# A change to a kernel

A Trainium2 kernel in raw Bass. Each change is traced through the code before it is run; then its result is given, and at the end why.

## The inputs

The reference program's inputs, by name, type and shape:

~~~text
L0_attn_x: float32 [16, 512, 128]
L0_attn_basis: float32 [128, 128]
L0_attn_q_coeffs: float32 [32, 128]
L0_attn_k_coeffs: float32 [32, 128]
L0_attn_v_coeffs: float32 [32, 128]
L0_attn_o_coeffs: float32 [32, 128]
L0_attn_decay_logit: float32 []
L0_attn_out_scale: float32 []
L0_ffn_router_w: float32 [128, 4]
L0_ffn_router_b: float32 [4]
L0_ffn_load_balancer: float32 [4]
L0_ffn_sw_w1: float32 [128, 512]
L0_ffn_sw_w3: float32 [128, 512]
L0_ffn_sw_w2: float32 [512, 128]
L0_ffn_me_eq_w: float32 [128, 128]
L0_ffn_me_eq_b: float32 [128]
L0_ffn_me_wv: float32 [128, 128]
L0_ffn_me_bv: float32 [128]
L0_ffn_me_wo: float32 [128, 128]
L0_ffn_me_bo: float32 [128]
L0_ffn_me_c1w: float32 [128, 256]
L0_ffn_me_c1b: float32 [256]
L0_ffn_me_c2w: float32 [256, 128]
L0_ffn_me_c2b: float32 [128]
L0_ffn_ce_syn_w: float32 [128, 128]
L0_ffn_ce_syn_b: float32 [128]
L0_ffn_ce_wv: float32 [128, 128]
L0_ffn_ce_bv: float32 [128]
L0_ffn_ce_wo: float32 [128, 128]
L0_ffn_ce_bo: float32 [128]
L0_ffn_ce_n1g: float32 [128]
L0_ffn_ce_n1b: float32 [128]
L0_ffn_ce_f1w: float32 [128, 256]
L0_ffn_ce_f1b: float32 [256]
L0_ffn_ce_f2w: float32 [256, 128]
L0_ffn_ce_f2b: float32 [128]
L0_ffn_ce_n2g: float32 [128]
L0_ffn_ce_n2b: float32 [128]
L0_ffn_ce_gen_w: float32 [128, 128]
L0_ffn_ce_gen_b: float32 [128]
L0_ffn_ml_w1: float32 [128, 512]
L0_ffn_ml_b1: float32 [512]
L0_ffn_ml_w2: float32 [512, 128]
L0_ffn_ml_b2: float32 [128]
~~~

## The kernel

This version passes the check below. Parts that the changes do not touch are left out, as marked.

~~~python
from contextlib import ExitStack
import concourse.bass as bass
from concourse import mybir
F32 = mybir.dt.float32
F32R = mybir.dt.float32r
I32 = mybir.dt.int32
ALU = mybir.AluOpType
ACT = mybir.ActivationFunctionType
AX = mybir.AxisListType
P = 128
GROUPS = 16
T = 512
NT = T // P
PAIRS = GROUPS // 2
C = 32
E = 4
I = 512
EPS = 1e-5
DMA_INC = 16
# ... lines 20 to 38 left out
        "n2g", "n2b", "ml_b10", "ml_b11", "ml_b12", "ml_b13", "ml_b2"]
ROWS = {"gen_b": (0, P), "router_b": (P, E), "balancer": (P + E, E), "decay_logit": (P + 2 * E, 1),
        "out_scale": (P + 2 * E + 1, 1), "me_c2b": (P + 2 * E + 2, P)}
RCOLS = 2 * (P + E + 1)
SPLIT, _at = {}, 0
for _name, _width in (("w1", I), ("w3", I), ("ml", I), ("f1", 2 * P), ("f2", 2 * P), ("w2", I), ("me", 2 * P), ("qk", 4 * C)):
    SPLIT[_name] = _at
    _at += _width
# ... lines 47 to 53 stand in the diff
BEHIND = NT - 1
SWAPS = P // B
ZEROTH = BEHIND * P - 1
DIAGONALS = ZEROTH + 1 + 2 * P
UNITS = ["tok0", "tok1", "tok2", "tok3", "a0", "b0", "c0", "c1", "c2", "c3", "st", "sc",
         "a1", "b1", "f1_0", "f1_1", "a2", "b2", "a3", "b3", "e3", "f2", "m0", "m1"]
NU = len(UNITS)
BANKS = 4
assert 2 * NU % BANKS == 0
class Group:
    def __init__(self, pair, off):
        self.pair, self.off = pair, off
        self.par = off % 2
    def next(self):
        return Group(self.pair, self.off + 1)
    def prev(self):
        return Group(self.pair, self.off - 1)
    def count(self, per, n):
        return self.pair * (2 * per) + (self.off * per + n)
    def half(self, per, n):
# ... lines 74 to 76 left out
    def bank(self, unit):
        return (NU * self.off + UNITS.index(unit)) % BANKS
# ... lines 79 to 82 left out
def wait(eng, sem, value):
    if not isinstance(value, int) or value > 0:
        eng.wait_ge(sem, value)
def build(nc: bass.Bass, x: bass.AP, weights: bass.AP, vecs: bass.AP, rows: bass.AP, out: bass.AP):
    with ExitStack() as ctx:
        def sb(name, shape, dt=F32):
            return ctx.enter_context(nc.sbuf_tensor(name, shape, dt))
        def sem(name):
            return ctx.enter_context(nc.semaphore(name))
# ... lines 92 to 99 left out
        ident = sb("ident", [P, P])
# ... lines 101 to 107 left out
        nhalf = sb("nhalf", [P, NT])
# ... lines 109 to 116 left out
        OUT = [sb(f"OUT{k}", [P, NT, P]) for k in range(2)]
# ... lines 118 to 128 left out
        Q = sb("Q", [3 * C, T], F32R)
        K = sb("K", [3 * C, T], F32R)
        coef_r = sb("coef_r", [P, NT])
        th = sb("th", [P, NT, T])
        hid = {e: sb(f"hid{e}", [P, k, T]) for e, k in ((0, 4), (3, 4), (1, 2), (2, 2))}
        hidh = sb("hidh", [P, 2, T], F32R)
        hidl = sb("hidl", [P, 2, T], F32R)
        hid3h = sb("hid3h", [P, 4, T], F32R)
# ... lines 137 to 146 stand in the diff
        u = sb("u", [P, T])
        stats = {k: sb(f"stats_{k}", [P, NT, 6]) for k in "xcu"}
        mv = {k: sb(f"mv_{k}", [P, NT, 2]) for k in "xcu"}
        negmean = {k: sb(f"negmean_{k}", [P, NT]) for k in "xc"}
        veps = {k: sb(f"veps_{k}", [P, NT]) for k in "xcu"}
        rstd = {k: sb(f"rstd_{k}", [P, NT]) for k in "xcu"}
        more = sb("more", [P, NT, E, E])
        lean = sb("lean", [P, NT, E])
        tlean = sb("tlean", [P, NT, E])
        half = sb("half", [P, NT, E])
        coef = [sb(f"coef{k}", [P, NT, E]) for k in range(2)]
        oT = sb("oT", [C, P])
        back = sb("back", [NT * C, T])
        backh, backl = (sb(name, [NT * C, T], F32R) for name in ("backh", "backl"))
        me_x1, me_x2 = (sb(name, [P, P + 1]) for name in ("me_x1", "me_x2"))
        ce_x1 = sb("ce_x1", [P, P])
# ... lines 163 to 174 stand in the diff
        vec_loaded = sem("vec_loaded")
        row_loaded = sem("row_loaded")
        bias_rows_loaded = sem("bias_rows_loaded")
        ce_linked = sem("ce_linked")
        fold_high = sem("fold_high")
        x_loaded = [sem(f"x_loaded{k}") for k in range(2)]
        out_stored = [sem(f"out_stored{k}") for k in range(2)]
        pool_const = sem("pool_const")
# ... lines 183 to 194 left out
        released = [sem(f"released{b}") for b in range(BANKS)]
# ... lines 196 to 201 left out
        e3_kept = sem("e3_kept")
# ... lines 203 to 219 left out
        h2_ready = sem("h2_ready")
        h2_high = sem("h2_high")
        h2_low = sem("h2_low")
        lean_ready = sem("lean_ready")
        tlean_ready = sem("tlean_ready")
        th_ready = sem("th_ready")
        att_ready = sem("att_ready")
        att_added = sem("att_added")
# ... lines 228 to 234 stand in the diff
        route_step = sem("route_step")
        hid3_high = sem("hid3_high")
        hid3_low = sem("hid3_low")
        e3_swapped = sem("e3_swapped")
# ... lines 239 to 248 stand in the diff
        def w(name, first=0, width=None):
            at, full = COL[name]
            return W[:, at + first:at + first + (full if width is None else width)]
        def vec(name):
            n = VECS.index(name)
            return VEC[:, n:n + 1]
        def row(name):
            at, width = ROWS[name]
            return ROW[:, at:at + width]
        ALL = [S[0], S[1], S[2], S[3], EX[0], EX[1], ATT]
# ... lines 259 to 263 left out
        bank_of = [n % len(ALL) if n < len(FIRST) else ALL.index(EX[SETUP_EX[MM[n]]]) for n in range(len(MM))]
# ... lines 265 to 279 left out
        def _(sp):
            def load_x(g):
                sp.dma_start(X[g.par][:, :, :], x[g.index()].rearrange("(t p) h -> p t h", p=P)) \
                    .then_inc(x_loaded[g.par], DMA_INC)
            load_x(Group(0, 0))
            for n, (a, b) in enumerate(SPAN):
                sp.dma_start(W[:, a:b], weights[:, a:b]).then_inc(w_loaded[n], DMA_INC)
            load_x(Group(0, 1))
            for name in ("gen_b", "me_c2b"):
                at, width = ROWS[name]
                sp.dma_start(row(name), rows[0:1, at:at + width].broadcast_to([P, width])) \
                    .then_inc(bias_rows_loaded, DMA_INC)
            sp.wait_ge(decay_step, DECAY_STEPS)
            diagonals = falling[:, :]
            source, start = diagonals.tensor, diagonals.offset + ZEROTH
            sp.dma_start(depth[:, :], bass.AP(source, start, [diagonals.ap[0], [-1, P], [1, 2]])) \
                .then_inc(depth_loaded, DMA_INC)
            sp.dma_start(mask[:, :], bass.AP(source, start + 1, [diagonals.ap[0], [-1, P], [1, P]])) \
                .then_inc(mask_loaded, DMA_INC)
            for n in range(BEHIND):
                sp.dma_start(reach[n * C:(n + 1) * C, :], bass.AP(source, start - (P - 1) - n * P,
                                                                  [diagonals.ap[0], [0, C], [1, BEHIND * P]])) \
                    .then_inc(mask_loaded, DMA_INC)
            def swap_back(dst, way, done):
                for j in range(SWAPS):
                    sp.dma_start(dst[j * B:(j + 1) * B, :, :].rearrange("p t (i q) -> p t i q", q=B),
                                 bass.AP(way.tensor, way.offset + j * B, [[T, B], [P, NT], [B * T, P // B], [1, B]])) \
                        .then_inc(done, DMA_INC)
            def swap_x(g):
                sp.wait_ge(x_normed, g.count(NT, NT))
# ... lines 310 to 340 stand in the diff
                    sp.wait_ge(last_mixed, (n + 1) * half)
                    sp.dma_start(out[g.index()].rearrange("(t p) h -> p t h", p=P)[:, n * half:(n + 1) * half, :],
                                 OUT[g.par][:, n * half:(n + 1) * half, :]).then_inc(out_stored[g.par], DMA_INC)
            turns(sp, turn, last_store)
            for k in range(2):
                sp.wait_ge(out_stored[k], DMA_INC * (PAIRS + k))
        @block.gpsimd
        def _(pool):
# ... lines 349 to 353 left out
            const(pool.memset(nhalf[:, :], -0.5))
            const(pool.memset(minus1[:, :], -1.0))
            const(pool.memset(eps4[:, :], EPS))
            const(pool.memset(ident[:, :], 0.0))
            const(pool.memset(back[:, :], 0.0))
            const(pool.affine_select(out=ident[:, :], in_=ident[:, :], compare_op=ALU.not_equal, fill=1.0, base=0,
                                     pattern=[[-1, P]], channel_multiplier=1))
            const(pool.tensor_scalar(center[:, :], ident[:, :], 1.0, -1.0 / P, ALU.mult, ALU.add))
# ... lines 362 to 364 left out
            def root(k):
                pool.tensor_tensor(veps[k][:, :], mv[k][:, :, 1], eps4[:, :], ALU.add)
                pool.tensor_tensor(negmean[k][:, :], mv[k][:, :, 0], minus1[:, :], ALU.mult)
                pool.drain()
                return pool.tensor_tensor(rstd[k][:, :], veps[k][:, :], nhalf[:, :], ALU.pow)
            def norm(k, src, dst, done):
                root(k)
                pool.drain()
                for t in range(NT):
                    pool.tensor_scalar(dst[:, t, :], src[:, t, 0:P], negmean[k][:, t:t + 1], rstd[k][:, t:t + 1],
                                       ALU.add, ALU.mult).then_inc(done, 1)
            def norm_x(g):
                pool.wait_ge(x_stats, g.count(1, 1))
                norm("x", X[g.par], xn, x_normed)
            pool.wait_ge(x_stats, 1)
            root("x").then_inc(first_root, 1)
            def low_weights(splits):
                for n in splits:
                    first_col, name, width = WEIGHT_SPLITS[n]
                    pool.wait_ge(split_high, n + 1)
                    src = w(name, 0, width)
                    cols = slice(first_col, first_col + width)
                    pool.tensor_tensor(WL[:, cols], src, WH[:, cols], ALU.subtract).then_inc(split_low, 1)
            pool.wait_ge(x_normed, NT)
            low_weights(range(FIRST_SPLITS))
            def turn(g, first, last):
                pool.wait_ge(c_stats, g.count(1, 1))
                norm("c", pl, n1, c_normed)
# ... lines 393 to 400 stand in the diff
                        .then_inc(hid3_low, 1)
                pool.wait_ge(hid_high, g.count(1, 1))
# ... lines 403 to 417 stand in the diff
                pool.tensor_tensor(bias2[:, :, :], gen_bias[:, :].unsqueeze(1).broadcast_to(wide),
                                   coef[g.par][:, :, 2:3].broadcast_to(wide), ALU.mult)
                pool.drain()
                pool.tensor_tensor(bias1[:, :, :], bias1[:, :, :], bias2[:, :, :], ALU.add)
                pool.drain()
                ins = pool.tensor_tensor(OUT[g.par][:, :, :], OUT[g.par][:, :, :], bias1[:, :, :], ALU.add)
                ins.then_inc(biases_added, 1)
            def root_u(g):
# ... lines 426 to 432 stand in the diff
            small = slice(P, P + 2 * E + 2)
            act.dma_start(ROW[:, small], rows[0:1, small].broadcast_to([P, 2 * E + 2])).then_inc(row_loaded, DMA_INC)
            act.dma_start(VEC[:, :], vecs).then_inc(vec_loaded, DMA_INC)
            act.wait_ge(row_loaded, DMA_INC)
            act.activation(table_pick[:, :], row("decay_logit"), ACT.Gelu)
            act.activation(decay[:, :], row("decay_logit"), ACT.Tanh, scale=0.5).then_inc(decay_tanh, 1)
            def take_x(g):
                act.wait_ge(x_turned, g.count(1, 1))
                act.copy(xh[g.par][:, :], TR[:, :]).then_inc(x_high, 1)
            def high_weights(n):
                first_col, name, width = WEIGHT_SPLITS[n]
                act.wait_ge(w_loaded[LOAD_OF[name]], DMA_INC)
                src = w(name, 0, width)
                act.copy(WH[:, first_col:first_col + width], src).then_inc(split_high, 1)
            act.wait_ge(vec_loaded, DMA_INC)
            act.wait_ge(w_loaded[LOAD_OF["ce_x0"]], DMA_INC)
# ... lines 449 to 473 left out
            act.wait_ge(w_loaded[LOAD_OF["gen_w"]], DMA_INC)
            act.mul(gen_s[:, :], w("gen_w"), vec("n2g")).then_inc(setup_act, 1)
            act.copy(bcast[:, 1, :], vec("n2b").broadcast_to([P, P])).then_inc(setup_act, 1)
            def turn(g, first, last):
                def unit(name):
                    act.wait_ge(unit_ready, g.count(NU, UNITS.index(name) + 1))
                    return S[g.bank(name)], released[g.bank(name)]
# ... lines 481 to 494 left out
                if first:
                    act.wait_ge(depth_loaded, DMA_INC)
# ... lines 497 to 509 left out
                for j in range(4):
                    act.wait_ge(released[g.bank(f"c{j}")], g.uses_before(f"c{j}") + 1)
                    act.copy(hid3h[:, j, :], hid[3][:, j, :]).then_inc(hid3_high, 1)
                act.wait_ge(found_ready, g.count(1, 1))
                act.copy(foundh[:, :], ATT[:, 0, :]).then_inc(found_taken, 1)
                if first:
                    act.wait_ge(w_loaded[LOAD_OF["sw_w2"]], DMA_INC)
                    act.mul(scaled[:, :], w("sw_w2"), 0.5).then_inc(half_done, 1)
                for j in range(2):
                    f, free = unit(f"f1_{j}")
                    act.activation(hid[2][:, j, :], f[:, :], ACT.Relu, bias=vec(f"f1b{j}")).then_inc(free, 1)
                act.wait_ge(released[g.bank("f1_1")], g.uses_before("f1_1") + 1)
                act.copy(hidh[:, :, :], hid[2][:, :, :]).then_inc(hid_high, 1)
                half_gate(2)
                act.wait_ge(lean_ready, g.count(1, 1))
                act.activation(tlean[:, :, :], lean[:, :, :], ACT.Tanh).then_inc(tlean_ready, 1)
# ... lines 526 to 532 stand in the diff
                    m, free = unit(f"m{j}")
                    act.activation(hid[1][:, j, :], m[:, :], ACT.Gelu, bias=me_b[:, j:j + 1]).then_inc(free, 1)
            turns(act, turn, lambda g: None)
        @block.vector
        def _(dve):
            chain = [0]
            def link(ins):
                chain[0] += 1
                ins.then_inc(setup_dve, 1)
                dve.wait_ge(setup_dve, chain[0])
            def x_moments(g):
                dve.wait_ge(x_loaded[g.par], g.half(DMA_INC, DMA_INC))
                for t in range(NT):
                    dve.bn_stats(stats["x"][:, t, :], X[g.par][:, t, :])
                dve.drain()
# ... lines 548 to 558 left out
            decay_link(dve.tensor_scalar(falling[:, ZEROTH - 1:ZEROTH], decay[0:1, :], 0.5, 0.5, ALU.mult, ALU.add))
            n = 1
            while n < ZEROTH:
# ... lines 562 to 564 left out
                decay_link(dve.tensor_scalar(falling[:, ZEROTH - n - more_powers:ZEROTH - n],
                                             falling[:, ZEROTH - more_powers:ZEROTH],
                                             falling[:, ZEROTH - n:ZEROTH - n + 1], None, ALU.mult))
# ... lines 568 to 577 left out
            dve.tensor_tensor(tokb[:, P:P + E], row("router_b"), row("balancer"), ALU.add)
# ... lines 579 to 588 left out
            for t in range(NT):
                dve.tensor_scalar(xn[:, t, :], X[0][:, t, :], negmean["x"][:, t:t + 1], rstd["x"][:, t:t + 1],
                                  ALU.add, ALU.mult).then_inc(x_normed, 1)
# ... lines 592 to 595 left out
            def x_low(g):
                dve.wait_ge(x_high, g.count(1, 1))
                dve.tensor_tensor(xl[g.par][:, :], TR[:, :], xh[g.par][:, :], ALU.subtract).then_inc(x_split, 1)
# ... lines 599 to 601 left out
            dve.wait_ge(vec_loaded, DMA_INC)
            def found_rest(g):
                dve.wait_ge(found_taken, g.count(1, 1))
                dve.tensor_tensor(foundl[:, :], ATT[:, 0, :], foundh[:, :], ALU.subtract).then_inc(found_low, 1)
            def fold_first():
                dve.wait_ge(w_loaded[LOAD_OF["me_x0"]], DMA_INC)
                product("me1")
                dve.tensor_scalar(me_x1[:, P:P + 1], prod("me1", cols=P + 1)[:, P:P + 1], vec("me_bv"), None, ALU.add)
# ... lines 610 to 612 left out
            def fold_second():
                product("me2")
                dve.tensor_scalar(me_x2[:, P:P + 1], prod("me2", cols=P + 1)[:, P:P + 1], vec("me_bo"), None, ALU.add)
                took(dve.tensor_copy(me_x2[:, 0:P], prod("me2")))
                product("gen_b")
                dve.wait_ge(bias_rows_loaded, 2 * DMA_INC)
                took(dve.tensor_tensor(gen_bias[:, :], prod("gen_b"), row("gen_b"), ALU.add))
            def fold_last():
                me = slice(SPLIT["me"], SPLIT["me"] + 2 * P)
                product("me")
                dve.wait_ge(setup_mm, len(MM))
                link(dve.tensor_copy(WH[:, me], prod("me", cols=2 * P)))
                took(dve.tensor_tensor(WL[:, me], prod("me", cols=2 * P), WH[:, me], ALU.subtract))
# ... lines 626 to 642 stand in the diff
                dve.wait_ge(ex_taken[1], g.count(1, 1))
                for t in range(NT):
                    ins = dve.scalar_tensor_tensor(out=OUT[g.par][:, t, :], in0=EX[EX_BANK[2]][:, t, :],
                                                   scalar=coef_r[:, t:t + 1], in1=OUT[g.par][:, t, :],
                                                   op0=ALU.mult, op1=ALU.add)
                ins.then_inc(ex_taken[2], 1)
            def expert0(g):
# ... lines 650 to 660 stand in the diff
            def last_u_moments():
                dve.wait_ge(u_turned, 1)
# ... lines 663 to 675 stand in the diff
            def turn(g, first, last):
                def unit(name):
                    dve.wait_ge(unit_ready, g.count(NU, UNITS.index(name) + 1))
                    return S[g.bank(name)], released[g.bank(name)]
                def masked_scores():
                    sc, free = unit("sc")
# ... lines 682 to 691 stand in the diff
                rs = [0]
                def route(ins):
                    rs[0] += 1
                    ins.then_inc(route_step, 1)
                    dve.wait_ge(route_step, g.count(ROUTE_STEPS, rs[0]))
                logit = pl[:, :, P:P + E]
                same = TR[:, 0:NT * E * E].rearrange("p (t e f) -> p t e f", t=NT, e=E)
                again, rank, top = (TR[:, (E + n) * NT * E:(E + n + 1) * NT * E].rearrange("p (t e) -> p t e", t=NT)
# ... lines 700 to 703 left out
                for t in range(NT):
                    dve.wait_ge(kv_taken, g.count(NT, t + 1))
                    dve.tensor_tensor(pl[:, t, :], S[g.bank(f"tok{t}")][:, 0:LOGW], tokb[:, :], ALU.add) \
                        .then_inc(released[g.bank(f"tok{t}")], 1)
                for t in range(NT):
                    b = g.bank(f"tok{t}")
                    dve.wait_ge(released[b], g.uses_before(f"tok{t}") + 1)
                    dve.bn_stats(stats["c"][:, t, :], pl[:, t, 0:P])
                dve.drain()
# ... lines 713 to 729 stand in the diff
                    fold_first()
                if not first:
                    expert0(g.prev())
                if first:
                    dve.wait_ge(mask_loaded, (1 + BEHIND) * DMA_INC)
                dve.tensor_tensor(qd[:, :], qk_bank[0:BEHIND * C, 0:BEHIND * P], reach[:, :], ALU.mult) \
                    .then_inc(qd_ready, 1)
                masked_scores()
                dve.wait_ge(h2_high, g.count(1, 1))
                dve.tensor_tensor(h2l[:, :], h2[:, :], h2h[:, :], ALU.subtract).then_inc(h2_low, 1)
                if first:
                    fold_second()
# ... lines 742 to 748 stand in the diff
                route(dve.tensor_tensor(same, other, mine, ALU.is_equal))
                route(dve.tensor_tensor(same, same,
                                        earlier[:, :, :].unsqueeze(1).broadcast_to([P, NT, E, E]), ALU.mult))
                route(dve.tensor_tensor(more[:, :, :, :], other, mine, ALU.is_gt))
                route(dve.tensor_tensor(same, more[:, :, :, :], same, ALU.add))
                if not first:
                    found_rest(g)
                route(dve.tensor_reduce(rank, same, AX.X, ALU.add))
                route(dve.scalar_tensor_tensor(out=top, in0=rank, scalar=1.5, in1=logit,
                                               op0=ALU.is_lt, op1=ALU.mult))
                route(dve.tensor_reduce(topsum, top, AX.X, ALU.add))
# ... lines 760 to 798 stand in the diff
                u_combine(g)
                def zero(t):
                    dve.wait_ge(last_zero, t + 1)
                    dve.scalar_tensor_tensor(out=OUT[g.par][:, t, :], in0=S[t][:, 0:P],
                                             scalar=coef[g.par][:, t, 0:1], in1=OUT[g.par][:, t, :],
                                             op0=ALU.mult, op1=ALU.add).then_inc(last_step, 1)
# ... lines 805 to 824 stand in the diff
                                             op0=ALU.mult, op1=ALU.add).then_inc(last_mixed, 1)
            turns(dve, turn, tail)
        @block.tensor
        def _(pe):
            done = [0]
            def setup(name, n_out, lhsT, rhs=None, rows_=P):
                assert MM[done[0]] == name
# ... lines 832 to 834 left out
                pairs = ((lhsT, rhs),) if rhs is not None else lhsT
# ... lines 836 to 841 left out
            pe.wait_ge(w_loaded[LOAD_OF["ce_x0"]], DMA_INC)
            setup("ce1", P + 1, w("ce_wv"), w("ce_x0"))
            pe.wait_ge(w_loaded[LOAD_OF["basisT"]], DMA_INC)
# ... lines 845 to 848 left out
            setup("ce", P, ((ce_x1[:, :], w("ce_wo")), (w("ce_x0", 0, P), ident[:, :])))
            pe.wait_ge(ce_linked, 3)
            setup("ce_b", P, ((bcast[:, 0, :], w("ce_wo")), (bcast[:, 2, :], ident[:, :])))
            def idle_products(count, cols):
                for _ in range(count):
                    pe.matmul(ATT[:, 0, :][:, 0:cols], ident[:, :], W[:, 0:cols], start=True, stop=True)
            def turn_x(g):
                for t in range(NT):
                    pe.wait_ge(x_normed, g.count(NT, t + 1))
                    ins = pe.transpose(TR[:, t * P:(t + 1) * P], xn[:, t, :], ident[:, :])
# ... lines 859 to 862 left out
            def fold_first():
                pe.wait_ge(w_loaded[LOAD_OF["me_x0"]], DMA_INC)
# ... lines 865 to 870 left out
                setup("gen_b", P, bcast[:, 1, :], w("gen_w"))
            def fold_last():
                after("me2")
                setup("me", 2 * P, me_x2[:, 0:P], w("me_c1w"))
                for j in range(2):
                    ins = pe.matmul(prod("me_b")[:, j:j + 1], w("me_c1w", j * P, P),
                                    me_x2[:, P:P + 1], start=True, stop=True)
# ... lines 878 to 884 stand in the diff
                    for j in range(4):
                        ins = pe.matmul(EX[EX_BANK[0]][:, t, :], hid[0][:, j, t * P:(t + 1) * P],
                                        scaled[:, j * P:(j + 1) * P], start=(j == 0), stop=(j == 3))
                ins.then_inc(ex_ready[0], 1)
            def expert3(g):
                pe.wait_ge(ex_taken[1], g.prev().count(1, 1))
# ... lines 891 to 900 stand in the diff
                    for j in range(2):
                        ins = pe.matmul(EX[EX_BANK[1]][:, t, :], hid[1][:, j, t * P:(t + 1) * P],
# ... lines 903 to 909 stand in the diff
                    ins = pe.matmul(EX[EX_BANK[2]][:, t, :], u[:, t * P:(t + 1) * P], gen_c[:, :],
                                    start=True, stop=True)
# ... lines 912 to 918 stand in the diff
                ins.then_inc(ex_ready[2], 1)
                b = g.bank("b3")
                pe.wait_ge(released[b], g.uses_before("b3") + 1)
                for name in UNITS[-BANKS:]:
                    b = g.bank(name)
                    pe.wait_ge(released[b], g.uses_before(name) + 1)
                for t in range(NT):
                    for j in range(4):
                        ins = pe.matmul(S[t][:, 0:P], hid[0][:, j, t * P:(t + 1) * P],
                                        scaled[:, j * P:(j + 1) * P], start=(j == 0), stop=(j == 3))
# ... lines 929 to 935 stand in the diff
                        pe.wait_ge(u_read, 1)
                    else:
                        pe.wait_ge(last_step, 1)
                    for j in range(2):
                        ins = pe.matmul(LAST1[t], hid[1][:, j, t * P:(t + 1) * P],
                                        w("me_c2w", j * P, P), start=(j == 0), stop=(j == 1))
                    ins.then_inc(last_tile, 1)
            def turn(g, first, last):
                def fill(name):
                    wait(pe, released[g.bank(name)], g.uses_before(name))
                    return S[g.bank(name)]
                def three(name, col, hi, lo):
                    bank = fill(name)
                    wh, wl = WH[:, col:col + P], WL[:, col:col + P]
                    pe.matmul(bank[:, :], wh, hi, start=True, stop=False)
                    pe.matmul(bank[:, :], wh, lo, start=False, stop=False)
                    pe.matmul(bank[:, :], wl, hi, start=False, stop=True).then_inc(unit_ready, 1)
                h, l = xh[g.par][:, :], xl[g.par][:, :]
# ... lines 954 to 957 left out
                for t in range(NT):
                    bank = fill(f"tok{t}")
                    pe.matmul(bank[:, 0:TOKW], h[:, t * P:(t + 1) * P], TH[:, :], start=True, stop=False)
                    pe.matmul(bank[:, 0:TOKW], h[:, t * P:(t + 1) * P], TL[:, :], start=False, stop=False)
                    pe.matmul(bank[:, 0:TOKW], l[:, t * P:(t + 1) * P], TH[:, :], start=False, stop=True) \
# ... lines 963 to 965 left out
                if not first:
                    pe.wait_ge(att_added, g.prev().count(1, 1))
# ... lines 968 to 979 left out
                bank = fill("st")
                for n in range(BEHIND):
                    ins = pe.matmul(bank[n * C:(n + 1) * C, 0:C], kd[:, n, :], kv[:, n + 1, C:2 * C],
                                    start=True, stop=True)
                ins.then_inc(unit_ready, 1)
                for t in range(NT):
                    pe.wait_ge(c_normed, g.count(NT, t + 1))
                    ins = pe.transpose(TR[:, t * P:(t + 1) * P], n1[:, t, :], ident[:, :])
                ins.then_inc(c_turned, 1)
                pe.wait_ge(qk_split, g.count(1, 1))
                bank = fill("sc")
                for s in range(NT):
                    here = slice(s * P, (s + 1) * P)
                    ins = pe.matmul(bank[:, here], K[:, here], Q[:, here], start=True, stop=True)
                ins.then_inc(unit_ready, 1)
                gates(1)
                if not first:
                    expert1(g.prev())
                if not first:
                    expert2(g.prev())
                for name in ("sc", "st"):
                    b = g.bank(name)
                    pe.wait_ge(released[b], g.uses_before(name) + 1)
                pe.wait_ge(qd_ready, g.count(1, 1))
                for t in range(NT):
                    ins = pe.matmul(ATT[t * C:(t + 1) * C, 0, :], kv[:, t, C:2 * C], pr[:, t, :],
                                    start=True, stop=(t == NT - 1))
                for t in range(BEHIND):
                    ins = pe.matmul(ATT[t * C:(t + 1) * C, 0, :], state[:, :], qd[:, t * P:(t + 1) * P],
# ... lines 1009 to 1038 left out
                bank = fill("f2")
                for j in range(2):
                    pe.wait_ge(hid_low, g.count(2, j + 1))
                    wh, wl = (m[:, SPLIT["f2"] + j * P:SPLIT["f2"] + (j + 1) * P] for m in (WH, WL))
                    pe.matmul(bank[:, :], wh, hidh[:, j, :], start=(j == 0), stop=False)
                    pe.matmul(bank[:, :], wh, hidl[:, j, :], start=False, stop=False)
                    ins = pe.matmul(bank[:, :], wl, hidh[:, j, :], start=False, stop=(j == 1))
# ... lines 1046 to 1050 left out
                if not last:
                    if first:
                        pe.wait_ge(half_done, 1)
                        pe.wait_ge(setup_took, len(TAKEN))
                    expert0(g)
                if last:
                    b = g.bank("f2")
                    pe.wait_ge(released[b], g.uses_before("f2") + 1)
                    pe.wait_ge(att_added, g.count(1, 1))
                    for t in range(NT):
                        ins = pe.transpose(ATT[:, t, :], u[:, t * P:(t + 1) * P], ident[:, :])
# ... lines 1062 to 1068 stand in the diff
IDLE_BEHIND = 3
POOL_CONSTS = 11
ACT_SETUP = 4
def kernel(**inputs):
    import numpy as np
    import concourse.bacc as bacc
    from concourse.bass_utils import run_bass_kernel_spmd
    a = {k[7:] if k.startswith("L0_ffn_") else k: np.asarray(v) for k, v in inputs.items()}
# ... lines 1077 to 1115 left out
~~~

## The check

Each version is built for the chip and then run in the instruction-level simulator with its race detector on. The run must end, and the outputs must be finite and agree with the reference within bounds. A version can fail by a data race, a semaphore race, a deadlock, NaN or inf, wrong values, a read of memory that it has not written, or a refusal by the build. The simulator fills memory that was never written with NaN and refuses most reads of bytes that still belong to an earlier tile.

## Change 1, to the kernel above

~~~diff
--- before.py
+++ after.py
@@ -47,7 +47,7 @@
 SCOLS = _at
 WEIGHT_SPLITS = [(SPLIT["w1"], "sw_w1", 2 * I), (SPLIT["ml"], "ml_w1", I + 2 * P), (SPLIT["f2"], "f2w", 2 * P + I)]
 FIRST_SPLITS = 2
-EX_BANK = {3: 0, 0: 1, 2: 1, 1: 0}
+EX_BANK = {0: 0, 1: 0, 2: 1, 3: 1}
 LOGW = P + E
 TOKW = LOGW + 2 * C
 B = 32
@@ -137,10 +137,8 @@
         hid3l = sb("hid3l", [P, 4, T], F32R)
         e3T = sb("e3T", [P, NT, P])
         e3b = sb("e3b", [P, NT, P])
-        e3t = sb("e3t", [P, NT, P])
         ub = sb("ub", [P, NT, P])
         ut = sb("ut", [P, NT, P])
-        bias1, bias2 = (sb(name, [P, NT, P]) for name in ("bias1", "bias2"))
         h2 = sb("h2", [P, T])
         h2h = sb("h2h", [P, T], F32R)
         h2l = sb("h2l", [P, T], F32R)
@@ -163,12 +161,14 @@
         gen_s = sb("gen_s", [P, P])
         bcast = sb("bcast", [P, 3, P])
         pr = sb("pr", [P, NT, P])
+        bias1, bias2 = (sb(name, [P, NT, P]) for name in ("bias1", "bias2"))
         gate = sb("gate", [P, 4, T])
         S = [ctx.enter_context(nc.psum_tensor(f"S{b}", [P, T], F32)) for b in range(BANKS)]
         TR = ctx.enter_context(nc.psum_tensor("TR", [P, T], F32))
         EX = [ctx.enter_context(nc.psum_tensor(f"EX{b}", [P, NT, P], F32)) for b in range(2)]
         ATT = ctx.enter_context(nc.psum_tensor("ATT", [P, NT, P], F32))
-        LAST1 = [EX[EX_BANK[0]][:, 0, :], EX[EX_BANK[3]][:, 0, :], ATT[:, 0, :], S[0][:, 0:P]]
+        LAST3 = EX_BANK[0]
+        LAST1 = [EX[EX_BANK[3]][:, 0, :], EX[EX_BANK[0]][:, 0, :], ATT[:, 0, :], S[0][:, 0:P]]
         qk_bank = ATT[:, :, :].rearrange("p t n -> p (t n)")
         turning = [nc.dram_tensor(f"turning{n}", (P, NT, P), F32, kind="Internal").ap() for n in range(3)]
         w_loaded = [sem(f"w_loaded{n}") for n in range(len(LOADS))]
@@ -228,7 +228,7 @@
         hid_high = sem("hid_high")
         hid_low = sem("hid_low")
         u_stats = sem("u_stats")
-        u_rstd = sem("u_rstd")
+        u_scaled = sem("u_scaled")
         ex_ready = [sem(f"ex_ready{e}") for e in range(E)]
         ex_taken = [sem(f"ex_taken{e}") for e in range(E)]
         biases_added = sem("biases_added")
@@ -239,10 +239,10 @@
         u_kept = sem("u_kept")
         u_swapped = sem("u_swapped")
         u_whole = sem("u_whole")
-        u_scaled = sem("u_scaled")
         u_turned = sem("u_turned")
         u_read = sem("u_read")
         last_tile = sem("last_tile")
+        last_e3 = sem("last_e3")
         last_zero = sem("last_zero")
         last_step = sem("last_step")
         last_mixed = sem("last_mixed")
@@ -310,31 +310,34 @@
                 sp.dma_start(turning[0], xn[:, :, :]).then_inc(x_kept, DMA_INC)
                 sp.wait_ge(x_kept, g.prev().count(DMA_INC, DMA_INC))
                 swap_back(xb, turning[0], x_swapped)
-            def swap_e3_and_u(g):
+            def keep_e3_and_u(g):
                 b = g.bank("e3")
                 sp.wait_ge(released[b], g.uses_before("e3") + 1)
                 sp.dma_start(turning[1], e3T[:, :, :]).then_inc(e3_kept, DMA_INC)
                 b = g.bank("f2")
                 sp.wait_ge(released[b], g.uses_before("f2") + 1)
                 sp.dma_start(turning[2], u[:, :].rearrange("p (t n) -> p t n", t=NT)).then_inc(u_kept, DMA_INC)
+            def swap_e3_and_u(g):
+                sp.wait_ge(e3_kept, g.count(DMA_INC, DMA_INC))
+                swap_back(e3b, turning[1], e3_swapped)
                 sp.wait_ge(u_kept, g.count(DMA_INC, DMA_INC))
                 swap_back(ub, turning[2], u_swapped)
-                sp.wait_ge(e3_kept, g.count(DMA_INC, DMA_INC))
-                swap_back(e3b, turning[1], e3_swapped)
             def store(g):
                 sp.wait_ge(ex_taken[3], g.count(1, 1))
                 sp.dma_start(out[g.index()].rearrange("(t p) h -> p t h", p=P), OUT[g.par][:, :, :]) \
                     .then_inc(out_stored[g.par], DMA_INC)
             def turn(g, first, last):
-                if not first:
-                    swap_e3_and_u(g.prev())
                 if not last:
                     swap_x(g.next())
                 if two_more(g):
                     sp.wait_ge(att_added, g.count(1, 1))
                     load_x(Group(g.pair, g.off + 2))
+                if not last:
+                    keep_e3_and_u(g)
                 if not first:
                     store(g.prev())
+                if not last:
+                    swap_e3_and_u(g)
             def last_store(g):
                 half = NT // 2
                 for n in range(2):
@@ -393,8 +396,6 @@
                 if first:
                     low_weights(range(FIRST_SPLITS, len(WEIGHT_SPLITS)))
                     norm_x(g.next())
-                if not first:
-                    root_u(g.prev())
                 for j in range(4):
                     pool.wait_ge(hid3_high, g.count(4, j + 1))
                     pool.tensor_tensor(hid3l[:, j, :], hid[3][:, j, :], hid3h[:, j, :], ALU.subtract) \
@@ -403,15 +404,24 @@
                 for j in range(2):
                     pool.tensor_tensor(hidl[:, j, :], hid[2][:, j, :], hidh[:, j, :], ALU.subtract) \
                         .then_inc(hid_low, 1)
+                weigh(g)
+                if not first:
+                    root_u(g.prev())
                 add_biases(g, first)
                 if two_more(g):
                     norm_x(Group(g.pair, g.off + 2))
+            def weigh(g):
+                pool.wait_ge(tlean_ready, g.count(1, 1))
+                pool.wait_ge(route_step, g.count(ROUTE_STEPS, ROUTE_STEPS))
+                pool.tensor_tensor(tlean[:, :, :], tlean[:, :, :], half[:, :, :], ALU.mult)
+                pool.drain()
+                pool.tensor_tensor(coef[g.par][:, :, :], tlean[:, :, :], half[:, :, :], ALU.add)
+                pool.drain()
             def add_biases(g, first):
                 if first:
                     pool.wait_ge(bias_rows_loaded, 2 * DMA_INC)
                     pool.wait_ge(setup_took, TAKEN.index("gen_b") + 1)
                 pool.wait_ge(att_added, g.count(1, 1))
-                pool.wait_ge(route_step, g.count(ROUTE_STEPS, ROUTE_STEPS))
                 wide = [P, NT, P]
                 pool.tensor_tensor(bias1[:, :, :], row("me_c2b").unsqueeze(1).broadcast_to(wide),
                                    coef[g.par][:, :, 1:2].broadcast_to(wide), ALU.mult)
@@ -426,7 +436,9 @@
                 pool.wait_ge(u_stats, g.count(1, 1))
                 pool.tensor_tensor(veps["u"][:, :], mv["u"][:, :, 1], eps4[:, :], ALU.add)
                 pool.drain()
-                pool.tensor_tensor(rstd["u"][:, :], veps["u"][:, :], nhalf[:, :], ALU.pow).then_inc(u_rstd, 1)
+                pool.tensor_tensor(rstd["u"][:, :], veps["u"][:, :], nhalf[:, :], ALU.pow)
+                pool.drain()
+                pool.tensor_tensor(coef_r[:, :], coef[g.par][:, :, 2], rstd["u"][:, :], ALU.mult).then_inc(u_scaled, 1)
             turns(pool, turn, root_u)
         @block.scalar
         def _(act):
@@ -526,7 +538,7 @@
                 half_gate(3)
                 if not last:
                     take_x(g.next())
-                wait(act, ex_ready[3], g.count(1, 0))
+                wait(act, e3_kept, g.count(DMA_INC, 0))
                 e3, free = unit("e3")
                 act.activation(e3T[:, :, :].rearrange("p t n -> p (t n)"), e3[:, :], ACT.Identity, bias=vec("ml_b2")).then_inc(free, 1)
                 for j in range(2):
@@ -626,17 +638,17 @@
                 product("me_b")
                 took(dve.tensor_tensor(me_b[:, :], prod("me_b", cols=2),
                                        VEC[:, VECS.index("me_c1b0"):VECS.index("me_c1b0") + 2], ALU.add))
-            def mix(g, e, added, count=None, src=None):
-                dve.wait_ge(ex_ready[e], g.count(1, 1))
-                dve.wait_ge(added, g.count(1, 1) if count is None else count)
-                for t in range(NT):
-                    ins = dve.scalar_tensor_tensor(out=OUT[g.par][:, t, :], in0=(src or EX[EX_BANK[e]])[:, t, :],
+            def mix(g, e, added, bank=None, ready=None):
+                if ready is None:
+                    dve.wait_ge(ex_ready[e], g.count(1, 1))
+                else:
+                    dve.wait_ge(ready, 1)
+                dve.wait_ge(added, g.count(1, 1))
+                for t in range(NT):
+                    ins = dve.scalar_tensor_tensor(out=OUT[g.par][:, t, :], in0=EX[EX_BANK[e] if bank is None else bank][:, t, :],
                                                    scalar=coef[g.par][:, t, e:e + 1], in1=OUT[g.par][:, t, :],
                                                    op0=ALU.mult, op1=ALU.add)
                 ins.then_inc(ex_taken[e], 1)
-            def expert2_coefs(g):
-                dve.wait_ge(u_rstd, g.count(1, 1))
-                dve.tensor_tensor(coef_r[:, :], coef[g.par][:, :, 2], rstd["u"][:, :], ALU.mult).then_inc(u_scaled, 1)
             def expert2(g):
                 dve.wait_ge(u_scaled, g.count(1, 1))
                 dve.wait_ge(ex_ready[2], g.count(1, 1))
@@ -650,11 +662,10 @@
                 mix(g, 0, biases_added)
             def expert1(g):
                 mix(g, 1, ex_taken[0])
-            def u_turn(g):
+            def u_moments(g):
                 dve.wait_ge(u_swapped, g.count(SWAPS * DMA_INC, SWAPS * DMA_INC))
                 dve.transpose(ut[:, :, :].rearrange("p t n -> p (t n)"), ub[:, :, :].rearrange("p t n -> p (t n)")) \
                     .then_inc(u_whole, 1)
-            def u_moments(g):
                 dve.wait_ge(u_whole, g.count(1, 1))
                 for t in range(NT):
                     dve.bn_stats(stats["u"][:, t, :], ut[:, t, :])
@@ -663,13 +674,19 @@
                 for t in range(NT):
                     ins = dve.bn_stats(stats["u"][:, t, :], ATT[:, t, :])
                 ins.then_inc(u_read, 1)
+            def sum_expert3(g):
+                dve.wait_ge(e3_swapped, g.count(SWAPS * DMA_INC, SWAPS * DMA_INC))
+                dve.wait_ge(ex_taken[2], g.count(1, 1))
+                dve.transpose(EX[EX_BANK[3]][:, :, :].rearrange("p t n -> p (t n)"),
+                              e3b[:, :, :].rearrange("p t n -> p (t n)")).then_inc(ex_ready[3], 1)
+                mix(g, 3, ex_taken[2])
             def u_combine(g):
                 dve.drain()
                 for t in range(NT):
                     ins = dve.bn_aggr(mv["u"][:, t, :], stats["u"][:, t, :])
                 ins.then_inc(u_stats, 1)
             def turn_next(g):
-                dve.wait_ge(route_step, g.count(ROUTE_STEPS, ROUTE_STEPS - 1))
+                dve.wait_ge(route_step, g.count(ROUTE_STEPS, ROUTE_STEPS))
                 dve.wait_ge(h2_ready, g.count(1, 1))
                 dve.wait_ge(x_swapped, g.count(SWAPS * DMA_INC, SWAPS * DMA_INC))
                 dve.transpose(TR[:, :], xb[:, :, :].rearrange("p t n -> p (t n)")).then_inc(x_turned, 1)
@@ -682,10 +699,15 @@
                     dve.tensor_tensor(pr[:, :, :], sc[:, :].rearrange("p (s t) -> p s t", s=NT),
                                       mask[:, :].unsqueeze(1).broadcast_to([P, NT, P]), ALU.mult).then_inc(free, 1)
                 def silu(j):
+                    swish(j)
+                    times(j)
+                def swish(j):
                     dve.wait_ge(th_ready, g.count(4, j + 1))
                     a, a_free = S[g.bank(f"a{j}")], released[g.bank(f"a{j}")]
                     dve.scalar_tensor_tensor(out=gate[:, j, :], in0=th[:, j, :], scalar=1.0, in1=a[:, :],
                                              op0=ALU.add, op1=ALU.mult).then_inc(a_free, 1)
+                def times(j):
+                    a_free = released[g.bank(f"a{j}")]
                     b, b_free = unit(f"b{j}")
                     dve.wait_ge(a_free, g.uses_before(f"a{j}") + 1)
                     dve.tensor_tensor(hid[0][:, j, :], gate[:, j, :], b[:, :], ALU.mult).then_inc(b_free, 1)
@@ -713,17 +735,15 @@
                 for t in range(NT):
                     ins = dve.bn_aggr(mv["c"][:, t, :], stats["c"][:, t, :])
                 ins.then_inc(c_stats, 1)
+                if not first:
+                    silu(0)
                 dve.wait_ge(qk_high, g.count(2, 1))
                 dve.tensor_tensor(Q[C:2 * C, :], qk_bank[C:2 * C, :], Q[C:2 * C, :], ALU.subtract)
-                silu(0)
-                if not first:
-                    u_turn(g.prev())
+                if first:
+                    silu(0)
                 dve.wait_ge(qk_high, g.count(2, 2))
                 dve.tensor_tensor(K[2 * C:3 * C, :], qk_bank[3 * C:4 * C, :], K[C:2 * C, :], ALU.subtract) \
                     .then_inc(qk_split, 1)
-                if not first:
-                    u_moments(g.prev())
-                    u_combine(g.prev())
                 if first:
                     x_moments(g.next())
                 if first:
@@ -742,7 +762,6 @@
                 silu(1)
                 if not first:
                     expert1(g.prev())
-                    expert2_coefs(g.prev())
                 if first:
                     found_rest(g)
                 route(dve.tensor_copy(again, logit))
@@ -760,39 +779,35 @@
                 dve.scalar_tensor_tensor(out=lean[:, :, :], in0=topsum.unsqueeze(2).broadcast_to([P, NT, E]),
                                          scalar=-0.5, in1=logit, op0=ALU.mult, op1=ALU.add).then_inc(lean_ready, 1)
                 route(dve.tensor_scalar(half[:, :, :], rank, 1.5, 0.5, ALU.is_lt, ALU.mult))
-                if not first:
-                    expert2(g.prev())
                 wait(dve, out_stored[g.par], g.half(DMA_INC, 0))
                 dve.wait_ge(att_ready, g.count(1, 1))
                 dve.tensor_tensor(OUT[g.par][:, :, :], ATT[:, :, :], X[g.par][:, :, :], ALU.add) \
                     .then_inc(att_added, 1)
-                silu(2)
+                swish(2)
+                if not first:
+                    u_moments(g.prev())
+                    u_combine(g.prev())
+                times(2)
                 if first:
                     fold_last()
                 silu(3)
+                if not last:
+                    turn_next(g)
                 if not first and not last:
-                    turn_next(g)
-                if not first:
-                    wait(dve, ex_taken[3], g.prev().count(1, 0))
-                    dve.wait_ge(e3_swapped, g.prev().count(SWAPS * DMA_INC, SWAPS * DMA_INC))
-                    dve.transpose(e3t[:, :, :].rearrange("p t n -> p (t n)"), e3b[:, :, :].rearrange("p t n -> p (t n)")) \
-                        .then_inc(ex_ready[3], 1)
-                if first:
-                    turn_next(g)
-                if not first:
-                    mix(g.prev(), 3, ex_taken[2], src=e3t)
-                dve.wait_ge(tlean_ready, g.count(1, 1))
-                route(dve.scalar_tensor_tensor(out=coef[g.par][:, :, :], in0=tlean[:, :, :], scalar=1.0,
-                                               in1=half[:, :, :], op0=ALU.add, op1=ALU.mult))
+                    expert2(g.prev())
                 f2, free = unit("f2")
                 dve.scalar_tensor_tensor(out=u[:, :], in0=f2[:, :], scalar=vec("f2b"), in1=h2[:, :],
                                          op0=ALU.add, op1=ALU.add).then_inc(free, 1)
                 if not last:
                     x_low(g.next())
+                if last:
+                    expert2(g.prev())
                 if two_more(g):
                     x_moments(Group(g.pair, g.off + 2))
+                if not first:
+                    sum_expert3(g.prev())
                 if last:
-                    mix(g, 3, biases_added)
+                    mix(g, 3, biases_added, LAST3, last_e3)
                 assert rs[0] == ROUTE_STEPS
             def tail(g):
                 last_u_moments()
@@ -805,20 +820,19 @@
                 dve.wait_ge(ex_taken[3], g.count(1, 1))
                 zero(0)
                 zero(1)
-                dve.wait_ge(u_rstd, g.count(1, 1))
-                dve.tensor_tensor(coef_r[:, :], coef[g.par][:, :, 2], rstd["u"][:, :], ALU.mult).then_inc(last_step, 1)
+                dve.wait_ge(u_scaled, g.count(1, 1))
                 dve.wait_ge(ex_ready[2], g.count(1, 1))
-                dve.wait_ge(last_step, 3)
+                dve.wait_ge(last_step, 2)
                 for t in range(NT):
                     dve.scalar_tensor_tensor(out=OUT[g.par][:, t, :], in0=TR[:, t * P:(t + 1) * P],
                                              scalar=coef_r[:, t:t + 1], in1=OUT[g.par][:, t, :],
                                              op0=ALU.mult, op1=ALU.add).then_inc(last_step, 1)
+                dve.wait_ge(last_step, 5)
+                zero(2)
                 dve.wait_ge(last_step, 6)
-                zero(2)
-                dve.wait_ge(last_step, 7)
                 zero(3)
                 for t in range(NT):
-                    dve.wait_ge(last_step, (4, 5, 8, 9)[t])
+                    dve.wait_ge(last_step, (3, 4, 7, 8)[t])
                     dve.wait_ge(last_tile, t + 1)
                     dve.scalar_tensor_tensor(out=OUT[g.par][:, t, :], in0=LAST1[t],
                                              scalar=coef[g.par][:, t, 1:2], in1=OUT[g.par][:, t, :],
@@ -878,7 +892,7 @@
                 ins.then_inc(setup_mm, 1)
             after("ce_b")
             def expert0(g):
-                wait(pe, ex_taken[2], g.count(1, 0))
+                wait(pe, ex_taken[1], g.count(1, 0))
                 b = g.bank("b3")
                 pe.wait_ge(released[b], g.uses_before("b3") + 1)
                 for t in range(NT):
@@ -891,10 +905,10 @@
                 b = g.bank("e3")
                 pe.wait_ge(released[b], g.uses_before("e3") + 1)
                 for t in range(NT):
-                    ins = pe.transpose(EX[EX_BANK[3]][:, t, :], e3T[:, t, :], ident[:, :])
-                ins.then_inc(ex_ready[3], 1)
+                    ins = pe.transpose(EX[LAST3][:, t, :], e3T[:, t, :], ident[:, :])
+                ins.then_inc(last_e3, 1)
             def expert1(g):
-                wait(pe, ex_taken[1], g.count(1, 0))
+                pe.wait_ge(ex_taken[0], g.count(1, 1))
                 b = g.bank("m1")
                 pe.wait_ge(released[b], g.uses_before("m1") + 1)
                 for t in range(NT):
@@ -903,7 +917,7 @@
                                         w("me_c2w", j * P, P), start=(j == 0), stop=(j == 1))
                 ins.then_inc(ex_ready[1], 1)
             def expert2(g):
-                pe.wait_ge(ex_taken[0], g.count(1, 1))
+                wait(pe, ex_taken[3], g.count(1, 0))
                 b = g.bank("f2")
                 pe.wait_ge(released[b], g.uses_before("f2") + 1)
                 for t in range(NT):
@@ -912,7 +926,7 @@
                 ins.then_inc(ex_ready[2], 1)
             def last_experts(g):
                 expert3(g)
-                pe.wait_ge(route_step, g.count(ROUTE_STEPS, ROUTE_STEPS - 1))
+                pe.wait_ge(route_step, g.count(ROUTE_STEPS, ROUTE_STEPS))
                 for t in range(NT):
                     ins = pe.matmul(TR[:, t * P:(t + 1) * P], u[:, t * P:(t + 1) * P], gen_c[:, :],
                                     start=True, stop=True)
@@ -929,7 +943,7 @@
                     ins.then_inc(last_zero, 1)
                 for t in range(NT):
                     if t == 0:
-                        pe.wait_ge(ex_taken[2], g.prev().count(1, 1))
+                        pe.wait_ge(ex_taken[3], g.prev().count(1, 1))
                     elif t == 1:
                         pe.wait_ge(ex_taken[3], g.count(1, 1))
                     elif t == 2:
@@ -1062,7 +1076,7 @@
                     ins.then_inc(u_turned, 1)
                     last_experts(g)
             turns(pe, turn, lambda g: None)
-ROUTE_STEPS = 10
+ROUTE_STEPS = 9
 DECAY_STEPS = 10
 DECAY_BEFORE_X = 8
 IDLE_BEFORE = 5
~~~

### Trace

1. Hunks in order.
- `EX_BANK` becomes {0:0, 1:0, 2:1, 3:1}.
- `e3t` is removed, and `bias1`/`bias2` only move. `LAST3` = 0, and `LAST1[0]`/`LAST1[1]` are re-derived.
- `u_rstd` is removed. `u_scaled` stays, and `last_e3` is new.
- SP: `keep_e3_and_u` and `swap_e3_and_u` are split and run in turn g, with `store(g.prev())` between them.
- Pool: `weigh` writes `tlean` and `coef`, and `root_u` writes `coef_r`.
- ACT: the wait before `e3T` changes from `ex_ready[3]` to `e3_kept`.
- DVE: `mix`, `u_moments` and `sum_expert3` (which transposes into EX[1]) change, `silu` is split, expert 2 and 3 move, and `last_step` is renumbered.
- PE: EX waits are rebound, `LAST3` is used, and `ROUTE_STEPS` becomes 9.

2. Does the route count fit? Copy `again` 1, is_equal 2, mult 3, is_gt 4, add 5, rank 6, top 7, topsum 8, `half` 9. The old tenth step was `coef`, now removed. `assert rs[0] == ROUTE_STEPS` holds at 9, and `turn_next` and `last_experts` still wait for `half`, as their old "minus 1" did.

3. Is `coef` correct and ordered? The old value is (tlean+1)·half and the new one is tlean·half + half: equal. `weigh` waits for `tlean_ready` and route step 9, with `pool.drain()` after each op. All operands are SBUF, legal for Pool. DVE reads `coef` in `mix(g, 0, biases_added)`, and `biases_added` follows `weigh`. DVE rewrites `half` in turn g+1 after `expert0(g.prev())`, which waited for `biases_added`; ACT rewrites `tlean` after the later `lean_ready`. `coef[par]` is rewritten at g+2, after DVE's turn g+1 has produced its `mix(g, 3)`. Closed.

4. Is `coef_r` safe? Pool writes it after `u_stats(g)`, and DVE issues that after `expert2(g-1)`, the previous reader. `expert2` waits for `u_scaled`. In the last turn `expert2(g.prev())` precedes the tail's `u_combine`. Closed by the `u_stats` and `u_scaled` waits.

5. EX banks. EX[0]: `expert0(g)` waits for `ex_taken[1]` of g-1, and `expert1(g)` for `ex_taken[0]` of g. EX[1]: `expert2(g)` waits for `ex_taken[3]` of g-1. The DVE transpose of expert 3 waits for `ex_taken[2]` of g, and writes fp32, legal in PSUM. For the last group, `expert3` writes EX[0] after `ex_taken[1]` of prev; `LAST1[0]` = EX[1] waits for `ex_taken[3]` of prev; `LAST1[1]` = EX[0] waits for `ex_taken[3]` of g. No bank conflict.

6. Tail numbers. zero(0) 1, zero(1) 2, the four TR mixes 3 to 6, zero(2) after 5 gives 7, zero(3) after 6 gives 8. The final waits (3, 4, 7, 8) match tiles 0 to 3. PE's `last_step` ≥ 1 still means that S[0] was read. `last_e3` rises once, in the last group, and is waited for at 1.

7. Can the engines lock? For middle turn g, SP does swap_x(g+1), keep(g), store(g-1), swap(g). keep(g) needs DVE's `f2` release, which needs expert2(g-1). That needs `u_scaled`, whose `u_stats` comes from `u_moments(g-1)`, needing `u_swapped` issued at the end of SP turn g-1. store(g-1) needs `sum_expert3(g-1)`, which needs `e3_swapped(g-1)`, also issued in turn g-1. PE's expert2(g-1) needs `ex_taken[3]` of g-2, from the end of DVE turn g-1. Pool raises `hid_low` before `weigh`, so f2 is not held up by it. No cycle appears in the printed lines. For group 0 the zero-valued waits are skipped; the last turn issues no keep or swap.

8. Moved `silu(0)`: the Q subtraction raises no semaphore, so delaying it holds up nobody until `qk_split`, which already followed silu(0). `times(2)` waits for a2's release, raised by `swish(2)`. Both close.

9. SBUF targets of the swaps. `swap(g)` overwrites `e3b` and `ub` after `store(g-1)` waited for `ex_taken[3]` of g-1, past both DVE transposes. `u` is rewritten after `u_swapped(g-1)`, which follows `u_kept(g-1)`. `e3T` is rewritten after `e3_kept`. Closed.

10. DRAM buffers. Three are shared by all groups. `turning[2]`: keep(g) waits for f2's release, and DVE reached it after waiting for `u_swapped(g-1)`. `turning[0]`: the write of x(g+1) follows x normalisation, whose statistics DVE took after the `turn_next(g-1)` that waited for `x_swapped(g)`.

11. `turning[1]`: keep(g) writes it after `released[e3]` of g. Is `swap_back(e3b, turning[1])` of g-1 known to be finished reading? Formerly ACT waited for `ex_ready[3]` of g-1 before e3T(g); DVE raised that after `e3_swapped(g-1)`. Now ACT waits only for `e3_kept(g-1)`, which covers the first DMA and not the four reads. ACT also passed `take_x(g+1)`, hence `x_turned(g+1)`, hence u_moments(g-1). But DVE's wait for `e3_swapped(g-1)` sits in `sum_expert3(g.prev())`, after turn_next, the `u` write and x_moments. SP's own waits before keep(g) (`x_normed`, `x_kept`, `att_added`) do not include it either. For g=1: group 0's reads reach `e3_swapped` = 64, but the write for group 1 can be issued with nobody having waited for 64.

12. Does the queue close it? The e3 swaps are issued before the u swaps, and `u_swapped(g-1)` is waited for. The Trainium skill's DMA page says that within one SDMA engine's queue a later completion implies that the earlier one finished reading, yet it names the completion semaphore as the ordering an author has, and nothing orders DMAs across the 16 engines. If both sets spread alike, the silicon would likely be safe; a detector that counts semaphores would see the write of `turning[1]` unordered with the four reads.

13. Weighing. Arithmetic, PSUM banks, counts and liveness hold. The one gap is the DRAM write-after-read on `turning[1]`, opened by replacing the `ex_ready[3]` wait. It recurs in every middle turn, whatever the values. The forecast is a reported data race, with real doubt because same-queue DMA order may be credited.

Verdict before the run: it fails with a data race (chance of passing: 40 in 100).

### Result

The version passed the check. It also gave the right result on a Trainium2 chip.

## Why change 1 passed

A near version failed with a semaphore race:

~~~text
SemaphoreRace: DVE (I-2101) waits for semaphore $171 ex_ready3 >= 15, which can be met by PE (I-3340) (incremented it to 15) and also by DVE (I-2099) (incremented it to 16): on hardware the wait may pass after either.
~~~

From that version to this one:

~~~diff
--- before.py
+++ after.py
@@ -243,4 +243,5 @@
         u_read = sem("u_read")
         last_tile = sem("last_tile")
+        last_e3 = sem("last_e3")
         last_zero = sem("last_zero")
         last_step = sem("last_step")
@@ -638,6 +639,9 @@
                 took(dve.tensor_tensor(me_b[:, :], prod("me_b", cols=2),
                                        VEC[:, VECS.index("me_c1b0"):VECS.index("me_c1b0") + 2], ALU.add))
-            def mix(g, e, added, bank=None):
-                dve.wait_ge(ex_ready[e], g.count(1, 1))
+            def mix(g, e, added, bank=None, ready=None):
+                if ready is None:
+                    dve.wait_ge(ex_ready[e], g.count(1, 1))
+                else:
+                    dve.wait_ge(ready, 1)
                 dve.wait_ge(added, g.count(1, 1))
                 for t in range(NT):
@@ -804,5 +808,5 @@
                     sum_expert3(g.prev())
                 if last:
-                    mix(g, 3, biases_added, LAST3)
+                    mix(g, 3, biases_added, LAST3, last_e3)
                 assert rs[0] == ROUTE_STEPS
             def tail(g):
@@ -903,5 +907,5 @@
                 for t in range(NT):
                     ins = pe.transpose(EX[LAST3][:, t, :], e3T[:, t, :], ident[:, :])
-                ins.then_inc(ex_ready[3], 1)
+                ins.then_inc(last_e3, 1)
             def expert1(g):
                 pe.wait_ge(ex_taken[0], g.count(1, 1))
~~~

Two places carry the change.

**`turning[1]`.** `keep_e3_and_u(g)` overwrites it while the `swap_back(e3b, turning[1], e3_swapped)` reads of g-1 have no direct wait. But e3's swaps are now issued before u's, with like shapes on the same SP queue. In `turn`, DVE runs `u_moments(g.prev())`, which waits for all of `u_swapped`, before `turn_next(g)`. That raises `x_turned`. ACT's `take_x(g.next())` needs it before writing `e3T`, whose release SP awaits. The Trainium skill's DMA page says an increment lands only after that SDMA engine's earlier writes. Within one ring a later packet's write also comes after an earlier packet's read, so u's landed writes mean finished e3 reads.

**`ex_ready[3]`.** DVE's `sum_expert3` raises it 15 times for groups 0 to 14. In the near version PE's final `expert3` raised it too. PE could make it 15 before DVE's last transpose, so the wait for 15 in `mix(g, 3, ex_taken[2])` proved nothing about that transpose. The message names these incrementers; I-2099 is a transpose of `sum_expert3`, the only printed DVE instruction that raises `ex_ready[3]`. `last_e3` gives PE its own semaphore.

The passing kernel also shared `ex_ready[3]`. There ACT's `wait(act, ex_ready[3], g.count(1, 0))` preceded `e3T`, so PE followed DVE's fifteenth increment. Now ACT waits for `e3_kept`. The semaphore rule comes from the message.

The trace in hindsight. Steps 12 and 13 went wrong. Step 11's facts hold: nobody waits for 64 on `e3_swapped` before that write. Step 12 found the right facts, "The e3 swaps are issued before the u swaps, and `u_swapped(g-1)` is waited for", then assumed that a detector "would see the write of `turning[1]` unordered". It left "If both sets spread alike" untested. The printed `swap_back` gives both sets SWAPS = 4 DMAs of 32 partitions with the same patterns, so k = 16 each time on the same engines. On each ring u's later writes come after e3's earlier reads, which closes the reads; that nothing orders different engines does not matter when all 16 have counted. Step 13 then counted this as "The one gap" and forecast a data race from it. How the detector credits this is not shown by the pass.

Step 6 closed `last_e3` with "rises once" and did not ask why it was needed. Step 11 saw that the ACT wait on `ex_ready[3]` was gone, but followed only its DRAM effect. It missed that the wait also kept PE's increment behind DVE's.

To carry over. When a change removes a wait on a semaphore raised by two engines, recount whether each remaining wait can be met by the other engine's increment. For DMA buffer reuse, check whether a later awaited DMA of the same shape on the same HWDGE queue already covers the earlier one's reads on every SDMA engine.
